# A change to a kernel

A Trainium2 kernel in raw Bass. Each change is traced through the code before it is run; then its result is given, and at the end why.

## The inputs

From the reference program:

~~~python
kernel_name = 'mk_gnn_ffn_d1_gnn_r8_f9ee32'
~~~

The reference program's inputs, by name, type and shape:

~~~text
x: float32 [6250, 256]
src: int32 [200000]
dst: int32 [200000]
edge_type_16: int32 [200000]
L0_gnn_relvectors: float32 [16, 256]
L0_gnn_w_ih: float32 [768, 256]
L0_gnn_w_hh: float32 [768, 256]
L0_gnn_b_ih: float32 [768]
L0_gnn_b_hh: float32 [768]
L0_ffn_Wg: float32 [256, 8]
L0_ffn_bg: float32 [8]
L0_ffn_W1: float32 [8, 256, 512]
L0_ffn_b1: float32 [8, 512]
L0_ffn_W2: float32 [8, 512, 256]
L0_ffn_b2: float32 [8, 256]
~~~

## The kernel

This version passes the check below. Parts that the changes do not touch are left out, as marked.

~~~python
from contextlib import ExitStack
from math import ceil, floor, sqrt
import numpy as np
import concourse.bass as bass
from concourse import mybir
F32 = mybir.dt.float32
BF16 = mybir.dt.bfloat16
F16 = mybir.dt.float16
F32R = mybir.dt.float32r
I32 = mybir.dt.int32
I16 = mybir.dt.int16
U8 = mybir.dt.uint8
# ... lines 13 to 15 left out
AX = mybir.AxisListType.X
ds = bass.ds
N, D, E, R = 6250, 256, 200000, 16
NE, H = 8, 512
KT = D // 128
# ... lines 21 to 26 left out
GC = 4
GE = GC * CH
GROUPS = 392
RT = -(-GROUPS // 128)
WIN = 48
# ... lines 32 to 44 left out
ZONES = [(0, 42, 2, 3, 42), (42, 58, 2, 4, 32), (58, 82, 2, 5, 24), (82, 102, 2, 6, 20), (102, 120, 2, 7, 18),
# ... lines 46 to 49 left out
GMAX = max(z[4] for z in ZONES)
# ... lines 51 to 54 left out
T = 2 * SUB
TILES = N // T
# ... lines 57 to 71 left out
BT = TILES // BANDS
TB = 256
RS = 6528
BLOCKS = (2 * N + NE * (TB - 1)) // TB
# ... lines 76 to 81 stand in the diff
        out += [(row, c, k, aw) for row in range(end - 1, first - 1, -1) for c in range(GC - k, -1, -k)]
    return out
def edge_batches():
    out, at = [], 0
    for first, end, k, aw, size in reversed(ZONES):
        n = (end - first) * GC // k
        assert n % size == 0 and size * aw <= 128 and first % 2 == 0
# ... lines 89 to 92 left out
BATCHED = edge_batches()
BATCHES = len(BATCHED)
BATCH_OF = [b for b, (_, size, _) in enumerate(BATCHED) for _ in range(size)]
LAST_OF = [first + size - 1 for first, size, _ in BATCHED]
def count_banks():
    out = []
    for first, size, aw in BATCHED:
        two = 2 * HIS * aw <= 512 and GROUPED[first][2] < GC
        at = first
# ... lines 102 to 119 left out
def group_cost(g):
    _, _, k, aw = GROUPED[g]
    size = BATCHED[BATCH_OF[g]][1]
# ... lines 123 to 125 left out
def plan():
# ... lines 127 to 130 left out
    for b in range(BATCHES):
        first = half[LAST_OF[b]] + 1
        end = half[BATCHED[b + 2][0]] if b + 2 < BATCHES else first + 4
# ... lines 134 to 139 left out
        at = 0
# ... lines 141 to 159 left out
HALF_OF, PIECE_AT, ADDED_AT, ORDER, BEGIN = plan()
READ = [h + 2 for h in BEGIN]
# ... lines 162 to 179 left out
    at = 0
# ... lines 181 to 187 left out
def bursts_of(h):
    out = []
    for g in groups_of(h):
        alone = len(BANKS[BANK_OF[g]]) == 1 and GROUPED[g][2] < GC
        before = out[-1][-1] if out else None
# ... lines 193 to 199 left out
def gather_turns(n, g):
# ... lines 201 to 204 left out
    first = sum(of < h for of in HALF_OF) + (len(bursts[0]) if bursts else 0)
# ... lines 206 to 215 left out
    for row in range(HEAD, GROUPS):
# ... lines 217 to 219 left out
    for n, (row, _, _, _) in enumerate(GROUPED):
# ... lines 221 to 227 left out
NROWC = 128
def shape_constants():
    ident = np.eye(128, dtype=np.float32)
    ramp = np.tile(np.concatenate([np.arange(WIN), np.arange(R), np.zeros(128 * len(WIDTHS))]).astype(np.float32), (128, 1))
    for n, aw in enumerate(WIDTHS):
        ramp[:, WIN + R + 128 * n:WIN + R + 128 * (n + 1)] = np.arange(128)[None, :] // aw == np.arange(128)[:, None]
    twice = np.tile(np.repeat(np.arange(IOTA), 2).astype(np.float16), (128, 1))
    row = np.arange(RT * 128)
# ... lines 236 to 238 left out
    for first, end, k, aw, _ in ZONES:
# ... lines 240 to 254 left out
    return ident, ramp, np.ascontiguousarray(cols), np.concatenate([twice, tri], axis=1)
def gnn_ffn_kernel(nc, x, src, dst, etype, rel, w_ih, w_hh, b_ih, b_hh, Wg, bg, W1, b1, W2, b2,
# ... lines 257 to 261 left out
    with ExitStack() as ctx:
        def sb(name, shape, dt=F32):
            return ctx.enter_context(nc.sbuf_tensor(name, shape, dt))
        def sem(name):
            return ctx.enter_context(nc.semaphore(name))
        ident = sb("ident", [128, 128])
# ... lines 268 to 276 left out
        rowc = sb("rowc", [128, NROWC])
# ... lines 278 to 298 left out
        dst_t = sb("dst_t", [128, GROUPS * GC], I16)
        typ_t = sb("typ_t", [128, GROUPS * GC], U8)
        base_i = sb("base_i", [1, GROUPS - HEAD], I32)
        group_i = sb("group_i", [GMAX, BATCHES], I32)
        group_f = sb("group_f", [GMAX, BATCHES])
# ... lines 304 to 306 left out
        ok = sb("ok", [128, 1])
        flag = sb("flag", [1, 1], I32)
        carry = sb("carry", [128, NE])
# ... lines 310 to 320 left out
        with ExitStack() as third:
            def late(name, shape, dt=F32):
                return third.enter_context(nc.sbuf_tensor(name, shape, dt))
# ... lines 324 to 326 left out
            xrows = late("xrows", [128, XR, 2, D + 1])
            gT = late("gT", [128, 2, HS, TB])
            gh = late("gh", [128, 2, HS, TB], F16)
            gl = late("gl", [128, 2, HS, TB], F16)
            xh = late("xh", [128, 2, KT, TB], F16)
            xl = late("xl", [128, 2, KT, TB], F16)
            yo = late("yo", [128, 2, 2, D])
            b2bc = late("b2bc", [128, NE, D])
# ... lines 335 to 341 stand in the diff
            nb = late("nb", [1, 8 * NE])
            nb_i = late("nb_i", [1, 2 * NE], I32)
        with ExitStack() as first:
            def early(name, shape, dt=F32):
                return first.enter_context(nc.sbuf_tensor(name, shape, dt))
# ... lines 347 to 349 left out
            wnat = early("wnat", [128, 2, 6, D])
            ones = early("ones", [128, 128])
            bias_rows = early("bias_rows", [44, 128])
# ... lines 353 to 403 left out
        wih_h = sb("wih_h", [128, KT, 3 * D], F32R)
        wih_l = sb("wih_l", [128, KT, 3 * D], F32R)
        whh_h = sb("whh_h", [128, KT, 3 * D], F32R)
        whh_l = sb("whh_l", [128, KT, 3 * D], F32R)
# ... lines 408 to 411 left out
        P = [ctx.enter_context(nc.psum_tensor(f"P{b}", [128, 512], F32)) for b in range(8)]
# ... lines 413 to 475 left out
        def zone_batches():
            at = 0
            for first, end, k, aw, size in ZONES:
                n = (end - first) * GC // (k * size)
                yield first, end, k, aw, size, slice(at, at + n)
                at += n
# ... lines 482 to 487 left out
        def _(sp):
# ... lines 489 to 517 left out
            sp.dma_start(bias_rows[0:32, :], b1.rearrange("e (s p) -> (e s) p", p=128)).then_inc(s_wnat, 16)
            sp.dma_start(bias_rows[32:38, :], b_ih.rearrange("(m p) -> m p", p=128)).then_inc(s_wnat, 16)
            sp.dma_start(bias_rows[38:44, :], b_hh.rearrange("(m p) -> m p", p=128)).then_inc(s_wnat, 16)
            sp.dma_start(rel_raw, rel).then_inc(s_rel, 16)
            sp.dma_start(wg[:, :, :], Wg.rearrange("(k p) e -> p k e", p=128)).then_inc(s_weights, 16)
            for j in range(2):
                sp.dma_start(bgb[:, j * NE:(j + 1) * NE], bg.rearrange("(a e) -> a e", a=1).to_broadcast([128, NE])).then_inc(s_weights, 16)
# ... lines 525 to 538 left out
            for first, end, k, aw, size, c in zone_batches():
                zone = base_dram[GC * first:GC * end].rearrange("(c g k) -> g c k", g=size, k=k)
                sp.dma_start(group_i[0:size, c].unsqueeze(2), zone[:, :, 0:1], allow_slow_non_contiguous=True).then_inc(s_groups, 16)
            tail = base_dram.rearrange("(n k) -> n k", k=GC)[HEAD:GROUPS, 0:1]
            sp.dma_start(base_i[0:1, :], tail.rearrange("n k -> k n"), allow_slow_non_contiguous=True).then_inc(s_groups, 16)
# ... lines 544 to 546 left out
            for e in range(NE):
                sp.dma_start(xs_dram[e * RS:e * RS + TB, :].rearrange("(j p) q -> p j q", p=128), pads).then_inc(s_init, 16)
# ... lines 549 to 564 left out
            for i in range(TILES):
# ... lines 566 to 585 left out
                        load_raw(job + 1)
                if i + 1 < TILES:
# ... lines 588 to 594 stand in the diff
            sp.wait_ge(x_stored, 16 * TILES)
# ... lines 596 to 602 stand in the diff
                                 b2.rearrange("e d -> (e d)").rearrange("(a n) -> a n", a=1).to_broadcast([128, NE * D])).then_inc(late_loaded, 16)
            for n in range(2):
                sp.wait_ge(y_added[n], 32 * ((BLOCKS + 1 - n) // 2))
        @block.gpsimd
        def _(pool):
            nc.gpsimd.memset(acc[:, :, :], 0.0).then_inc(s_zero, 1)
# ... lines 609 to 612 left out
            pool.wait_ge(s_tr, 3 * RT + 6)
            pool.wait_ge(s_bias, 1)
# ... lines 615 to 623 left out
            def scatter(i):
                pool.wait_ge(slots_ready, i + 1)
# ... lines 626 to 655 left out
            def earlier(b):
                return [pool.value_load(firsts[0:1, n * BLOCKS + b:n * BLOCKS + b + 1], min_val=32, max_val=16 * BLOCKS)
                        for n in range(min(b, 2))]
            before = earlier(0)
            for b in range(BLOCKS):
                pool.wait_ge(y_out, b + 1)
                for n in range(min(b, 2)):
                    pool.wait_ge(y_added[n], before[n])
# ... lines 664 to 668 left out
                if b + 1 < BLOCKS:
                    before = earlier(b + 1)
        @block.scalar
        def _(act):
            def out_table(q):
                n, r = divmod(q, RT)
                g = min(128, GROUPS - r * 128)
                act.wait_ge(s_tr, q + 1)
# ... lines 677 to 686 stand in the diff
                nc.scalar.activation(std[0:np_, c % 2, 0:nj], var[0:np_, c % 2, 0:nj], ACT.Sqrt, scale=DOWN * DOWN).then_inc(s_ln_std, 1)
            roots(0)
            for c in range(LN_CH + 1):
# ... lines 690 to 700 left out
                nc.scalar.activation(hs[0:np_, c * LN_J:c * LN_J + nj, 0:D], xc[0:np_, c % XB, 0:nj, :], ACT.Copy).then_inc(s_part1, 1)
# ... lines 702 to 706 left out
            def move_counts(n):
                act.wait_ge(counts_done, n + 1)
                nc.scalar.activation(cts[:, :], P[0][:, 256:256 + STEP_G * WIN], ACT.Copy).then_inc(cts_ready, 1)
            def move_group(g):
# ... lines 711 to 714 left out
                first, size, aw = BATCHED[b]
# ... lines 716 to 720 left out
                if n == 1:
                    nc.scalar.activation(amat[:, b % 2, :, s * aw:(s + 1) * aw],
                                         bank[:, 0:HIS * aw].rearrange("p (h w) -> p h w", w=aw), ACT.Copy).then_inc(a_moved, 1)
                else:
                    nc.scalar.activation(amat[:, b % 2, :, s * aw:(s + n) * aw].rearrange("p h (g w) -> p h g w", w=aw),
                                         bank[:, 0:n * HIS * aw].rearrange("p (g h w) -> p h g w", g=n, w=aw), ACT.Copy).then_inc(a_moved, n)
            def high_sums(b):
# ... lines 728 to 731 left out
                nc.scalar.activation(s_h[0:used, :], P[1 + 3 * (b % 2)][0:used, 0:D], ACT.Copy).then_inc(a_high, 1)
            def copy_hT(i):
# ... lines 734 to 736 left out
                nc.scalar.activation(h_h[:, :, :].rearrange("p k t -> p (k t)"), P[6][:, 0:KT * T], ACT.Copy, scale=DOWN).then_inc(hT_ready, 1)
# ... lines 738 to 762 left out
            def high_x2(i):
                act.wait_ge(x2_trans, i + 1)
                nc.scalar.activation(x2h[:, :, :].rearrange("p k t -> p (k t)"), P[5][:, 0:KT * T], ACT.Copy).then_inc(x2h_ready, 1)
            def high_weights(job):
# ... lines 767 to 771 left out
                nc.scalar.activation(parts[:, 0, :], raw[:, :], ACT.Copy, scale=(s1_up, s2_up)[job // NE]).then_inc(w_high, 1)
            def fast():
                act.wait_ge(s_small, 1)
# ... lines 775 to 780 stand in the diff
                        root(i)
                    if h + 4 in ADDED_AT:
# ... lines 783 to 797 left out
                    for i in stage_of(h, 8):
                        high_x2(i)
# ... lines 800 to 806 stand in the diff
                        nc.scalar.activation(cts[:, :], P[0][:, 256:256 + STEP_G * WIN], ACT.Copy).then_inc(g_cts, 1)
                    for i in range(b * BT, b * BT + BT):
# ... lines 809 to 817 left out
            paths(act, fast, general)
            def high_rows(b):
# ... lines 820 to 826 stand in the diff
                for q in range(2):
                    p = 2 * b + q
                    act.wait_ge(l1_done, p + 1)
                    for s in (2 * q, 2 * q + 1):
                        ins = nc.scalar.activation(gT[:, b % 2, s, :], P[2 + p % 3][:, (s % 2) * TB:(s % 2 + 1) * TB], ACT.Gelu,
# ... lines 832 to 845 left out
        def _(dve):
# ... lines 847 to 869 left out
            def coefficients(c):
# ... lines 871 to 876 left out
                nc.vector.scalar_tensor_tensor(nmr[0:np_, b, 0:nj], mv[0:np_, b, 0:nj, 0], -1.0, rstd[0:np_, b, 0:nj],
                                               ALU.mult, ALU.mult).then_inc(s_ln_coef, 1)
                dve.wait_ge(s_ln_coef, c + 1)
            def rest(c):
# ... lines 881 to 883 left out
                nc.vector.tensor_tensor(at[:, :, D:PD], xc[0:np_, c % XB, 0:nj, :], at[:, :, 0:D], ALU.subtract).then_inc(s_rest1, 1)
# ... lines 885 to 898 left out
            def bases():
# ... lines 900 to 914 left out
                nc.vector.tensor_reduce(vsum[:, :], viol[:, :, :].rearrange("p a b -> p (a b)"), AX, ALU.add).then_inc(s_viol, 1)
                link(nc.vector.tensor_tensor(lap_is[:, :, :], base_.unsqueeze(2).to_broadcast([128, RT * GC, LAPS]),
                                             laps.unsqueeze(1).to_broadcast([128, RT * GC, LAPS]), ALU.is_ge))
                link(nc.vector.tensor_reduce(lap[:, :, :].rearrange("p r c -> p (r c)"), lap_is[:, :, :], AX, ALU.add))
                link(nc.vector.tensor_tensor(lap[:, :, :], lap[:, :, :], each(lap_row), ALU.mult))
                link(nc.vector.tensor_tensor(lap[:, :, :], base4[:, :, :], lap[:, :, :], ALU.subtract))
                link(nc.vector.tensor_tensor(place[:, :, :], lap[:, :, :], each(off_row), ALU.add))
# ... lines 922 to 943 stand in the diff
                link(nc.vector.tensor_copy(wg3[:, :, 1, :], wg_rest[:, :, :]))
                link(nc.vector.tensor_tensor(wg3[:, :, 2, :], wg_rest[:, :, :], wg3[:, :, 1, :], ALU.subtract))
# ... lines 946 to 963 stand in the diff
            statistics(2)
            coefficients(1)
            statistics(3)
            coefficients(2)
            rest(0)
            edge_windows()
            rest(1)
# ... lines 971 to 976 left out
            rest(3)
# ... lines 978 to 980 left out
            rest(4)
            rest(5)
            rest(6)
# ... lines 984 to 990 stand in the diff
            def build(n):
                col = (HEAD + STEP_G * n) * GC
                nc.vector.tensor_tensor(targets_of(n % 2), per_pair(dst_t[:, col:col + SC], WIN), numbers(WIN), ALU.is_equal)
                nc.vector.tensor_tensor(types_of(onetype, n % 2),
                                        typ_t[:, col:col + SC].unsqueeze(2).to_broadcast([128, SC, R]),
                                        ramp[:, WIN:WIN + R].unsqueeze(1).to_broadcast([128, SC, R]), ALU.is_equal).then_inc(onehots, 1)
            places = {}
            def find_places(n):
                for g in range(STEP_G):
                    m = STEP_G * n + g
                    places[m] = dve.value_load(base_i[0:1, m:m + 1], min_val=RING0, max_val=RING0 + LIVE - 1)
            def add_sums(n):
                for g in range(STEP_G):
# ... lines 1004 to 1006 left out
                        dve.wait_ge(acc_added, m)
# ... lines 1008 to 1021 stand in the diff
                link(ins)
            def head_slots():
                dve.wait_ge(s_slots, 1)
                link(nc.vector.tensor_tensor(slot_at[:, :], P[4][:, 0:BATCHES], slot_less, ALU.add))
            def head_windows(pair, aw):
# ... lines 1027 to 1033 left out
                nc.vector.tensor_tensor(types_of(tone, pair % 2),
                                        typ_t[:, col:col + SC].unsqueeze(2).to_broadcast([128, SC, R]),
                                        ramp[:, WIN:WIN + R].unsqueeze(1).to_broadcast([128, SC, R]), ALU.is_equal).then_inc(a_windows, 1)
            def equal_to(buf, keys, row, size):
                shape = [128, 2, size, 2]
                of = keys[:, row * GC:(row + 1) * GC].rearrange("p (m t) -> p m t", t=2)
# ... lines 1040 to 1053 left out
            def low_sums(b):
# ... lines 1055 to 1060 left out
                nc.vector.tensor_tensor(s_l[0:used, :], P[1 + 3 * (b % 2)][0:used, D:PD], s_l[0:used, :], ALU.add).then_inc(a_low, 1)
            def head_add(b):
# ... lines 1063 to 1070 left out
                nc.vector.tensor_tensor(w, got, w, ALU.add).then_inc(a_added, 1)
            def take_sums(i, at, clear):
# ... lines 1073 to 1077 left out
                nc.vector.scalar_tensor_tensor(red_l[:, :, :], sums, DOWN, red_h[:, :, :], ALU.mult, ALU.subtract).then_inc(red_ready, 1)
# ... lines 1079 to 1081 left out
            def fast_sums(i):
# ... lines 1083 to 1088 left out
                if t >= BOUNDARY and ring_at == RING0:
                    over = acc[:, :, RING0 + LIVE:RING0 + LIVE + WIN]
                    first = acc[:, :, RING0:RING0 + WIN]
# ... lines 1092 to 1140 left out
            def low_x2(i):
                dve.wait_ge(x2h_ready, i + 1)
                nc.vector.tensor_tensor(x2l[:, :, :].rearrange("p k t -> p (k t)"), P[5][:, 0:KT * T],
                                        x2h[:, :, :].rearrange("p k t -> p (k t)"), ALU.subtract).then_inc(x2l_ready, 1)
            def choose(i):
# ... lines 1146 to 1161 left out
                nc.vector.tensor_tensor(mask[:, :, :], m12[:, 0, :, :], m12[:, 1, :, :], ALU.add).then_inc(mask_ready, 1)
            def number(i):
# ... lines 1164 to 1169 left out
                nc.vector.tensor_copy(slots[:, i % 2, :], slot_f[:, :]).then_inc(slots_ready, 1)
            def weight_max(job):
                dve.wait_ge(raw_loaded, 16 * (job + 1))
                nc.vector.tensor_reduce(wmax[:, job:job + 1], raw[:, :], AX, ALU.max, apply_absolute_value=True).then_inc(w_maxed, 1)
            def weight_tops():
# ... lines 1175 to 1177 left out
                nc.vector.tensor_reduce(wtops[:, 2:3], bias[:, 0:32], AX, ALU.max, apply_absolute_value=True).then_inc(w_tops, 1)
            def weight_diag():
# ... lines 1180 to 1183 left out
                nc.vector.tensor_scalar(wdiag[:, :], ident[0:3, 0:3], wtop[:, 0:1], None, ALU.mult).then_inc(w_diag, 1)
            def weight_scales():
# ... lines 1186 to 1194 left out
                nc.vector.tensor_scalar(z_down, wpow[:, 0:1], DOWN * 2.0 ** -14, None, ALU.mult)
                nc.vector.tensor_scalar(g_up, gbound[:, 3:4], 2.0 ** 15, None, ALU.mult)
                link(nc.vector.tensor_tensor(y_down, wpow[:, 1:2], gbound[:, 2:3], ALU.mult))
                nc.vector.tensor_scalar(y_down, y_down, 2.0 ** -29, None, ALU.mult).then_inc(w_scales, 1)
                dve.wait_ge(w_scales, 1)
            def low_weights(job):
# ... lines 1201 to 1212 stand in the diff
                    if s == 0 and 1 <= n <= NS:
                        add_sums(n - 1)
# ... lines 1215 to 1249 left out
                        residual(i)
                    for i in stage_of(h, 8):
# ... lines 1252 to 1257 stand in the diff
                        weight_tops()
                    if h == WJOBS + 4:
# ... lines 1260 to 1267 stand in the diff
                weight_tops()
                weight_diag()
                weight_scales()
                nc.vector.tensor_scalar_add(ramp_w[:, :], ramp[:, 0:WIN], float(T * RUNS[0][0][0])).then_inc(g_ramp, 1)
                moved = 1
                def window(v, s, n_ramp, column):
# ... lines 1274 to 1278 left out
                    nc.vector.tensor_scalar_add(ramp_w[:, :], ramp_w[:, :], float(WIN)).then_inc(g_ramp, 1)
                    dve.wait_ge(g_agg, v + 1)
                    win = acc[:, :, ds(column, WIN)]
                    for g in range(STEP_G):
# ... lines 1283 to 1285 left out
                        nc.vector.tensor_tensor(win, got, win, ALU.add).then_inc((g_half, g_added)[g], 1)
                    dve.wait_ge(g_added, v + 1)
                for b in range(BANDS):
                    runs = RUNS[b]
                    per_step = BW + len(runs)
                    with dve.Fori(0, STEPS // RING_S) as q:
# ... lines 1292 to 1294 left out
                        with dve.Fori(0, RING_S) as r:
                            s = q * RING_S + r
                            nc.vector.tensor_tensor(types_of(onetype, 0),
                                                    typ_t[:, ds(s * SC, SC)].unsqueeze(2).to_broadcast([128, SC, R]),
                                                    ramp[:, WIN:WIN + R].unsqueeze(1).to_broadcast([128, SC, R]), ALU.is_equal).then_inc(g_type, 1)
                            done = 0
                            for n, (first, _, windows) in enumerate(runs):
# ... lines 1302 to 1305 left out
                                after = runs[(n + 1) % len(runs)][0]
                                dve.wait_ge(g_ramp, s * per_step + (moved + done + n))
                                nc.vector.tensor_scalar_add(ramp_w[:, :], ramp_w[:, :],
                                                            float(T * (after - first) - WIN * windows)).then_inc(g_ramp, 1)
                    moved += STEPS * per_step
                    if b + 1 < BANDS:
                        dve.wait_ge(g_ramp, moved)
                        nc.vector.tensor_scalar_add(ramp_w[:, :], ramp_w[:, :],
                                                    float(T * (RUNS[b + 1][0][0] - runs[0][0]))).then_inc(g_ramp, 1)
# ... lines 1315 to 1330 left out
                    at = 0
                    for _, tiles, windows in runs:
# ... lines 1333 to 1383 stand in the diff
                nc.vector.tensor_scalar(firsts[:, :], brow_i[:, :], 32.0, None, ALU.max).then_inc(firsts_ready, 1)
            which = [None] * BLOCKS
            def take_w1(b):
                which[b] = dve.value_load(tab[0:1, BLOCKS + b:BLOCKS + b + 1], min_val=0, max_val=NE - 1)
                if b >= 2:
                    dve.wait_ge(gelu_done, 2 * (b - 1))
# ... lines 1390 to 1396 stand in the diff
                    dve.wait_ge(g_high, 2 * b + q + 1)
                    nc.vector.scalar_tensor_tensor(gl[:, b % 2, 2 * q:2 * q + 2, :], gT[:, b % 2, 2 * q:2 * q + 2, :], g_up,
                                                   gh[:, b % 2, 2 * q:2 * q + 2, :], ALU.mult, ALU.subtract).then_inc(g_low, 1)
            def give(b):
                dve.wait_ge(l2_done, b + 1)
                if b == 0:
                    dve.wait_ge(late_loaded, 16)
                if b >= 2:
# ... lines 1405 to 1411 stand in the diff
            low_rows(1)
            first_blocks()
            low_g(0)
            for b in range(BLOCKS):
                if b + 2 < BLOCKS:
                    low_rows(b + 2)
                    take_w1(b + 2)
                if b + 1 < BLOCKS:
                    low_g(b + 1)
# ... lines 1421 to 1431 stand in the diff
                    pe.wait_ge(s_natd, 1)
                for r in range(RT):
                    if q >= 4:
                        pe.wait_ge(s_tr_out, q - 3)
                    for j in range(GC):
# ... lines 1437 to 1456 stand in the diff
                        nc.tensor.matmul(P[0][:, f * STEP_G * WIN:(f + 1) * STEP_G * WIN], rels[:, part, f * 128:(f + 1) * 128],
                                         cts[:, :], start=(part == 0 and f == 0), stop=False)
# ... lines 1459 to 1577 left out
            def transpose_gru(i):
                pe.wait_ge(gru_ready, i + 1)
                if i:
                    pe.wait_ge(slots_ready, i)
# ... lines 1582 to 1609 left out
            def weight_transpose():
                pe.wait_ge(w_tops, 1)
                nc.tensor.transpose(P[5][0:3, 0:128], wtops[:, :], ident[:, :]).then_inc(w_trans, 1)
# ... lines 1613 to 1615 left out
            def fast():
                pe.wait_ge(s_small, 1)
                pe.wait_ge(s_groups, 16 * (len(ZONES) + 1) + 1)
                for first, end, k, aw, size, c in zone_batches():
                    ins = nc.tensor.matmul(P[4][:, c], to_slots[0:size, WIDTHS.index(aw), :], group_f[0:size, c], start=True, stop=True)
                ins.then_inc(s_slots, 1)
                next_counts(0)
# ... lines 1623 to 1628 stand in the diff
                        transpose_gru(i)
                    if bursts:
# ... lines 1631 to 1641 left out
                    of = max(len(bursts), 1)
# ... lines 1643 to 1660 left out
                        weight_spread()
                    if h == max(PIECE_AT):
# ... lines 1663 to 1669 stand in the diff
                for b in range(BANDS):
                    with pe.Fori(0, STEPS // RING_S) as q:
# ... lines 1672 to 1694 left out
                        score(i)
                        rank(i)
# ... lines 1697 to 1710 stand in the diff
            def weights(b, at, size):
                return flat_w[:, ds(which[b] * (4 * WCH) + at, size)]
            def layer1(b):
                which[b] = pe.value_load(tab[0:1, BLOCKS + b:BLOCKS + b + 1], min_val=0, max_val=NE - 1)
                pe.wait_ge(xl_ready, b + 1)
# ... lines 1716 to 1738 left out
            pe.wait_ge(tab_ready, 1)
# ... lines 1740 to 1767 left out
~~~

## The check

Each version is built for the chip and then run in the instruction-level simulator with its race detector on. The run must end, and the outputs must be finite and agree with the reference within bounds. A version can fail by a data race, a semaphore race, a deadlock, NaN or inf, wrong values, a read of memory that it has not written, or a refusal by the build. The simulator fills memory that was never written with NaN and refuses most reads of bytes that still belong to an earlier tile.

## Change 1, to the kernel above

~~~diff
--- before.py
+++ after.py
@@ -76,6 +76,7 @@
 XR = 6
 WCH = 1024
 WJOBS = 16
+GATE_BANKS = (6, 7, 2, 3, 4, 5)
 def edge_groups():
     out = []
     for first, end, k, aw, _ in reversed(ZONES):
@@ -335,7 +336,7 @@
             b1cur = late("b1cur", [128, 2, HS])
             le = late("le", [1, BLOCKS, NE])
             len_ = late("len", [1, BLOCKS, NE])
-            brow = late("brow", [1, 8, BLOCKS])
+            brow = late("brow", [1, 7, BLOCKS])
             firsts = late("firsts", [1, 2 * BLOCKS], I32)
             brow_i = late("brow_i", [1, 2 * BLOCKS], I32)
             tab = late("tab", [1, 2 * BLOCKS], I32)
@@ -588,7 +589,10 @@
                     sp.wait_ge(x2n_ready, i + 1)
                     sp.wait_ge(x_stored, 16 * (i + 1))
                     sp.dma_start(x1[:, :, :], node_rows(x, i + 1)).then_inc(x_loaded, 16)
+            def block_row(b):
+                return sp.value_load(tab[0:1, b:b + 1], min_val=0, max_val=NE * RS)
             sp.wait_ge(tab_ready, 1)
+            rows_at = [block_row(b) for b in range(2)]
             for n in range(2):
                 sp.wait_ge(scattered[n], 64 * ((TILES + 1 - n) // 2))
             sp.wait_ge(s_init, 16 * (NE + 1))
@@ -596,7 +600,7 @@
             for b in range(BLOCKS):
                 if b >= XR:
                     sp.wait_ge(y_added[b % 2], 32 * ((b - XR) // 2 + 1))
-                at = sp.value_load(tab[0:1, b:b + 1], min_val=0, max_val=NE * RS)
+                at = rows_at[b] if b < 2 else block_row(b)
                 sp.dma_start(xrows[:, b % XR, :, :], xs_dram[ds(at, TB), :].rearrange("(j p) q -> p j q", p=128)).then_inc(x_in[b % XR], 16)
                 if b == 1:
                     sp.dma_start(b2bc[:, :, :].rearrange("p e d -> p (e d)"),
@@ -677,10 +681,10 @@
                 o = (src_t, typ_t)[n][:, r * 128 * GC:(r * 128 + g) * GC].rearrange("p (g j) -> p g j", j=GC)
                 nc.scalar.activation(o, P[2 + q % 4][:, :].rearrange("p (j g) -> p g j", j=GC)[:, 0:g, :], ACT.Copy).then_inc(s_tr_out, 1)
             def out_weights(q):
-                act.wait_ge(s_tr, 3 * RT + q + 1)
+                act.wait_ge(s_tr, (2 if q < 2 else 3) * RT + q + 1)
                 w, m = (wih_h, whh_h)[q // 3], q % 3
                 nc.scalar.activation(w[:, :, m * 256:(m + 1) * 256],
-                                     P[(6, 7, 2, 3, 4, 5)[q]][:, :].rearrange("p (k m) -> p k m", k=KT), ACT.Copy).then_inc(s_tr_out, 1)
+                                     P[GATE_BANKS[q]][:, :].rearrange("p (k m) -> p k m", k=KT), ACT.Copy).then_inc(s_tr_out, 1)
             def roots(c):
                 np_, nj = chunk_rows(c)
                 act.wait_ge(s_ln_var, c + 1)
@@ -775,6 +779,8 @@
                 move_counts(0)
                 for h in range(ENDS):
                     n, s = divmod(h, 2)
+                    if h == 3:
+                        act.wait_ge(s_small, 3)
                     for i in stage_of(h, 2):
                         bias_hn(i)
                     for i in stage_of(h, 7):
@@ -800,7 +806,7 @@
                     if s == 1 and n + 1 < NS:
                         move_counts(n + 1)
             def general():
-                act.wait_ge(s_small, 1)
+                act.wait_ge(s_small, 3)
                 for b in range(BANDS):
                     with act.Fori(0, STEPS * BW) as v:
                         act.wait_ge(g_counts, v + (b * (STEPS * BW) + 1))
@@ -820,7 +826,7 @@
                 act.wait_ge(tx_done, b + 1)
                 if b >= 2:
                     act.wait_ge(l1_done, 2 * (b - 1))
-                nc.scalar.activation(xh[:, b % 2, :, :].rearrange("p k t -> p (k t)"), P[5][:, :], ACT.Copy).then_inc(xh_ready, 1)
+                nc.scalar.activation(xh[:, b % 2, :, :].rearrange("p k t -> p (k t)"), P[5 - 4 * (b % 2)][:, :], ACT.Copy).then_inc(xh_ready, 1)
             def gelu(b):
                 if b >= 2:
                     act.wait_ge(l2_done, b - 1)
@@ -922,22 +928,31 @@
                 nc.vector.tensor_copy(ident16[:, :], ident[:, :]).then_inc(s_base, 1)
                 dve.wait_ge(s_violb, 1)
                 link(nc.vector.tensor_scalar(ok[:, :], P[0][:, 0:1], 0.5, None, ALU.is_lt))
-                nc.vector.tensor_copy(flag[:, :], P[0][0:1, 0:1])
+                nc.vector.tensor_copy(flag[:, :], P[0][0:1, 0:1]).then_inc(s_flag, 1)
                 link(nc.vector.tensor_scalar(base_, base_, ok[:, 0:1], None, ALU.mult))
                 nc.vector.tensor_tensor(chunks, chunks, base_.unsqueeze(2).to_broadcast([128, RT * GC, CH]), ALU.subtract).then_inc(s_natd, 1)
             def targets():
                 for r in range(RT):
                     g = min(128, GROUPS - r * 128)
-                    dve.wait_ge(s_tr, 2 * RT + r + 1)
+                    dve.wait_ge(s_tr, 2 * RT + 2 + r + 1)
                     nc.vector.tensor_copy(dst_t[:, r * 128 * GC:(r * 128 + g) * GC].rearrange("p (g j) -> p g j", j=GC),
                                           P[2 + r % 4][:, :].rearrange("p (j g) -> p g j", j=GC)[:, 0:g, :]).then_inc(s_dst_out, 1)
-            def small_weights():
+            def small_relations():
                 dve.wait_ge(s_rel, 16)
                 link(nc.vector.tensor_scalar(rel_rest, rel_raw, UP, None, ALU.mult))
                 for part in range(PARTS):
                     link(nc.vector.tensor_copy(rels[0:R, part, :], rel_rest))
                     if part + 1 < PARTS:
                         link(nc.vector.tensor_tensor(rel_rest, rel_rest, rels[0:R, part, :], ALU.subtract))
+            def low_gates(jobs):
+                for q in jobs:
+                    dve.wait_ge(s_tr_out, 2 * RT + q + 1)
+                    (low_w, high_w), m = ((wih_l, wih_h), (whh_l, whh_h))[q // 3], q % 3
+                    ins = nc.vector.tensor_tensor(low_w[:, :, m * 256:(m + 1) * 256],
+                                                  P[GATE_BANKS[q]][:, :].rearrange("p (k m) -> p k m", k=KT),
+                                                  high_w[:, :, m * 256:(m + 1) * 256], ALU.subtract)
+                ins.then_inc(s_small, 1)
+            def small_weights():
                 dve.wait_ge(s_weights, 16 * 5)
                 link(nc.vector.tensor_copy(wg3[:, :, 0, :], wg[:, :, :]))
                 link(nc.vector.tensor_tensor(wg_rest[:, :, :], wg[:, :, :], wg3[:, :, 0, :], ALU.subtract))
@@ -946,18 +961,10 @@
                 nc.vector.tensor_scalar(bgb[:, :], bgb[:, :], UP, None, ALU.mult)
                 nc.vector.memset(ones3[:, :], 1.0)
                 nc.vector.tensor_copy(carry[:, :], rowc[:, 0:NE])
-                dve.wait_ge(s_tr_out, 2 * RT + 6)
-                for q in range(6):
-                    (low_w, high_w), m = ((wih_l, wih_h), (whh_l, whh_h))[q // 3], q % 3
-                    nc.vector.tensor_tensor(low_w[:, :, m * 256:(m + 1) * 256],
-                                            P[(6, 7, 2, 3, 4, 5)[q]][:, :].rearrange("p (k m) -> p k m", k=KT),
-                                            high_w[:, :, m * 256:(m + 1) * 256], ALU.subtract)
                 dve.wait_ge(s_bias, 1)
                 link(nc.vector.tensor_copy(bias[:, :], P[1][:, 0:44]))
                 link(nc.vector.tensor_tensor(half_rz[:, :], bihc[:, 0:4], bhhc[:, 0:4], ALU.add))
                 nc.vector.tensor_scalar(half_rz[:, :], half_rz[:, :], 0.5, None, ALU.mult).then_inc(s_small, 1)
-                dve.wait_ge(s_zero, 1)
-                dve.wait_ge(s_groups, 16 * (len(ZONES) + 1))
             statistics(0)
             statistics(1)
             coefficients(0)
@@ -984,7 +991,7 @@
             bases()
             targets()
             dve.wait_ge(s_tr_out, 2 * RT)
-            nc.vector.memset(ok[:, :], 0.0).then_inc(s_flag, 1)
+            dve.wait_ge(s_dst_out, RT)
             def lay_indices(n):
                 col = (HEAD + STEP_G * n) * GC
                 nc.vector.tensor_copy(idx[:, n % IDXR, :], src_t[:, col:col + SC]).then_inc(idx_ready, 1)
@@ -1008,14 +1015,17 @@
                     w = acc[:, :, ds(places[m], WIN)]
                     got = P[0][:, 0:KT * STEP_G * WIN].rearrange("p (k g n) -> p k g n", k=KT, g=STEP_G)[:, :, g, :]
                     nc.vector.tensor_tensor(w, got, w, ALU.add).then_inc(acc_added, 1)
+            def group_numbers():
+                dve.wait_ge(s_groups, 16 * (len(ZONES) + 1))
+                for first, end, k, aw, size, c in zone_batches():
+                    ins = nc.vector.tensor_copy(group_f[0:size, c], group_i[0:size, c])
+                ins.then_inc(s_groups, 1)
+                dve.wait_ge(s_zero, 1)
             def head_keys():
                 n = HEAD * GC
                 link(nc.vector.tensor_scalar(slo_i[:, :], src_t[:, 0:n], 127, None, ALU.bitwise_and))
                 nc.vector.tensor_copy(slo[:, :], slo_i[:, :])
                 link(nc.vector.tensor_tensor(comb[:, :], src_t[:, 0:n], slo_i[:, :], ALU.subtract))
-                for first, end, k, aw, size, c in zone_batches():
-                    ins = nc.vector.tensor_copy(group_f[0:size, c], group_i[0:size, c])
-                ins.then_inc(s_groups, 1)
                 for first, end, k, aw, size, c in zone_batches():
                     r = slice(GC * first, GC * end)
                     ins = nc.vector.scalar_tensor_tensor(comb[:, r], comb[:, r], aw / 128.0, dst_t[:, r], ALU.mult, ALU.add)
@@ -1201,12 +1211,48 @@
                 dve.wait_ge(w_high, job + 1)
                 nc.vector.scalar_tensor_tensor(parts[:, 1, :], raw[:, :], (s1_up, s2_up)[job // NE], parts[:, 0, :],
                                                ALU.mult, ALU.subtract).then_inc(w_low, 1)
+            late = [0]
+            def after(ins):
+                late[0] += 1
+                ins.then_inc(late_chain, 1)
+                dve.wait_ge(late_chain, late[0])
+            def tables():
+                first, lower, blocks = rowc[0:1, 0:NE], rowc[0:1, NE:NE + NE * NE], rowc[0:1, NE + NE * NE:NROWC]
+                lower = lower.rearrange("p (a b) -> p a b", a=NE)
+                dve.wait_ge(slots_ready, TILES)
+                n_e, n_b, cum = nb[:, 0:NE], nb[:, NE:2 * NE], nb[:, 2 * NE:3 * NE]
+                wide = len_[:, 0:NE, :]
+                after(nc.vector.tensor_tensor(n_e, carry[0:1, :], first, ALU.subtract))
+                after(nc.vector.tensor_scalar_add(nb_i[:, 0:NE], n_e, float(TB - 1)))
+                after(nc.vector.tensor_scalar(nb_i[:, NE:2 * NE], nb_i[:, 0:NE], 8, None, ALU.logical_shift_right))
+                after(nc.vector.tensor_copy(n_b, nb_i[:, NE:2 * NE]))
+                after(nc.vector.tensor_tensor(wide, lower, n_b.unsqueeze(1).to_broadcast([1, NE, NE]), ALU.mult))
+                after(nc.vector.tensor_reduce(cum, wide, AX, ALU.add))
+                shape = [1, BLOCKS, NE]
+                after(nc.vector.tensor_tensor(le[:, :, :], cum.unsqueeze(1).to_broadcast(shape), blocks.unsqueeze(2).to_broadcast(shape), ALU.is_le))
+                of, before, past, rest, row, which = [brow[:, n, :] for n in range(6)]
+                step = nb[:, 3 * NE:4 * NE]
+                nc.vector.memset(step, 0.0)
+                nc.vector.tensor_reduce(of, le[:, :, :], AX, ALU.add)
+                after(nc.vector.tensor_scalar(which, blocks, -float(TB), None, ALU.mult))
+                after(nc.vector.tensor_tensor(step[:, 0:NE - 1], carry[0:1, 1:NE], carry[0:1, 0:NE - 1], ALU.subtract))
+                after(nc.vector.scalar_tensor_tensor(step, n_b, float(TB), step, ALU.mult, ALU.add))
+                after(nc.vector.tensor_tensor(len_[:, :, :], le[:, :, :], step.unsqueeze(1).to_broadcast(shape), ALU.mult))
+                after(nc.vector.tensor_scalar(row, which, carry[0:1, 0:1], float(-TB), ALU.add, ALU.add))
+                nc.vector.tensor_scalar(past, of, float(NE) - 0.5, float(NE * RS), ALU.is_ge, ALU.mult)
+                after(nc.vector.tensor_reduce(before, len_[:, :, :], AX, ALU.add))
+                after(nc.vector.tensor_scalar(tab[:, BLOCKS:2 * BLOCKS], of, float(NE - 1), None, ALU.min))
+                after(nc.vector.tensor_tensor(row, row, before, ALU.add))
+                nc.vector.tensor_tensor(tab[:, 0:BLOCKS], row, past, ALU.max).then_inc(tab_ready, 1)
+                dve.wait_ge(tab_ready, 1)
             before_paths = count[0]
             def fast():
                 for n in range(LEAD):
                     lay_indices(n)
                 build(0)
-                small_weights()
+                small_relations()
+                low_gates((2, 3, 4))
+                group_numbers()
                 head_keys()
                 for h in range(ENDS):
                     n, s = divmod(h, 2)
@@ -1252,6 +1298,9 @@
                         second_norm(i, ORDER[i])
                     if h == 0:
                         head_slots()
+                    if h == 1:
+                        low_gates((0, 1, 5))
+                        small_weights()
                     if pass1_at(h) is not None:
                         weight_max(pass1_at(h))
                     if h == WJOBS + 3:
@@ -1260,8 +1309,13 @@
                         weight_diag()
                     if h == WJOBS + 5:
                         weight_scales()
+                tables()
             def general():
                 count[0] = before_paths
+                late[0] = 0
+                small_relations()
+                low_gates((2, 3, 4))
+                low_gates((0, 1, 5))
                 small_weights()
                 for job in range(WJOBS):
                     weight_max(job)
@@ -1333,51 +1387,14 @@
                         if windows * WIN > T * tiles:
                             link(nc.vector.memset(acc[:, :, at + T * tiles:at + windows * WIN], 0.0))
                         at += windows * WIN
+                tables()
             paths(dve, fast, general)
-            late = [0]
-            def after(ins):
-                late[0] += 1
-                ins.then_inc(late_chain, 1)
-                dve.wait_ge(late_chain, late[0])
-            def tables():
-                first, lower, blocks = rowc[0:1, 0:NE], rowc[0:1, NE:NE + NE * NE], rowc[0:1, NE + NE * NE:NROWC]
-                lower = lower.rearrange("p (a b) -> p a b", a=NE)
-                dve.wait_ge(slots_ready, TILES)
-                n_e, n_b, cum = nb[:, 0:NE], nb[:, NE:2 * NE], nb[:, 2 * NE:3 * NE]
-                wide = len_[:, 0:NE, :]
-                after(nc.vector.tensor_tensor(n_e, carry[0:1, :], first, ALU.subtract))
-                after(nc.vector.tensor_scalar_add(nb_i[:, 0:NE], n_e, float(TB - 1)))
-                after(nc.vector.tensor_scalar(nb_i[:, NE:2 * NE], nb_i[:, 0:NE], 8, None, ALU.logical_shift_right))
-                after(nc.vector.tensor_copy(n_b, nb_i[:, NE:2 * NE]))
-                after(nc.vector.tensor_tensor(wide, lower, n_b.unsqueeze(1).to_broadcast([1, NE, NE]), ALU.mult))
-                after(nc.vector.tensor_reduce(cum, wide, AX, ALU.add))
-                shape = [1, BLOCKS, NE]
-                after(nc.vector.tensor_tensor(le[:, :, :], cum.unsqueeze(1).to_broadcast(shape), blocks.unsqueeze(2).to_broadcast(shape), ALU.is_le))
-                of, before, past, rest, row, which = [brow[:, n, :] for n in range(6)]
-                step = nb[:, 3 * NE:4 * NE]
-                nc.vector.memset(step, 0.0)
-                nc.vector.tensor_reduce(of, le[:, :, :], AX, ALU.add)
-                after(nc.vector.tensor_scalar(which, blocks, -float(TB), None, ALU.mult))
-                after(nc.vector.tensor_tensor(step[:, 0:NE - 1], carry[0:1, 1:NE], carry[0:1, 0:NE - 1], ALU.subtract))
-                after(nc.vector.scalar_tensor_tensor(step, n_b, float(TB), step, ALU.mult, ALU.add))
-                after(nc.vector.tensor_tensor(len_[:, :, :], le[:, :, :], step.unsqueeze(1).to_broadcast(shape), ALU.mult))
-                after(nc.vector.tensor_scalar(row, which, carry[0:1, 0:1], float(-TB), ALU.add, ALU.add))
-                nc.vector.tensor_scalar(past, of, float(NE) - 0.5, float(NE * RS), ALU.is_ge, ALU.mult)
-                after(nc.vector.tensor_reduce(before, len_[:, :, :], AX, ALU.add))
-                after(nc.vector.tensor_scalar(tab[:, BLOCKS:2 * BLOCKS], of, float(NE - 1), None, ALU.min))
-                after(nc.vector.tensor_tensor(row, row, before, ALU.add))
-                nc.vector.tensor_tensor(tab[:, 0:BLOCKS], row, past, ALU.max).then_inc(tab_ready, 1)
-                dve.wait_ge(tab_ready, 1)
             def first_blocks():
                 n_b = nb[:, NE:2 * NE]
                 shape = [1, BLOCKS, NE]
-                blocks = rowc[0:1, NE + NE * NE:NROWC]
-                of, earlier, dead = brow[:, 0, :], brow[:, 6, :], brow[:, 7, :]
+                earlier = brow[:, 6, :]
                 after(nc.vector.tensor_tensor(len_[:, :, :], le[:, :, :], n_b.unsqueeze(1).to_broadcast(shape), ALU.mult))
-                nc.vector.tensor_scalar(dead, of, float(NE) - 0.5, None, ALU.is_ge)
                 after(nc.vector.tensor_reduce(earlier, len_[:, :, :], AX, ALU.add))
-                after(nc.vector.tensor_tensor(dead, dead, blocks, ALU.mult))
-                after(nc.vector.tensor_tensor(earlier, earlier, dead, ALU.max))
                 nc.vector.tensor_scalar_add(brow_i[:, 0:BLOCKS], earlier, 1.0)
                 after(nc.vector.tensor_copy(brow_i[:, BLOCKS:2 * BLOCKS], earlier))
                 after(nc.vector.tensor_scalar(brow_i[:, :], brow_i[:, :], 1, 5, ALU.logical_shift_right, ALU.logical_shift_left))
@@ -1390,7 +1407,7 @@
                 nc.vector.tensor_copy(b1cur[:, b % 2, :].unsqueeze(1), b1c[:, ds(which[b], 1), :]).then_inc(w1_ready, 1)
             def low_rows(b):
                 dve.wait_ge(xh_ready, b + 1)
-                nc.vector.tensor_tensor(xl[:, b % 2, :, :].rearrange("p k t -> p (k t)"), P[5][:, :],
+                nc.vector.tensor_tensor(xl[:, b % 2, :, :].rearrange("p k t -> p (k t)"), P[5 - 4 * (b % 2)][:, :],
                                         xh[:, b % 2, :, :].rearrange("p k t -> p (k t)"), ALU.subtract).then_inc(xl_ready, 1)
             def low_g(b):
                 for q in range(2):
@@ -1405,7 +1422,6 @@
                     dve.wait_ge(y_added[b % 2], 32 * (b // 2))
                 nc.vector.scalar_tensor_tensor(yo[:, b % 2, :, :], P[6 + b % 2][:, :].rearrange("p (j d) -> p j d", j=2), y_down,
                                                b2bc[:, ds(which[b], 1), :].to_broadcast([128, 2, D]), ALU.mult, ALU.add).then_inc(y_out, 1)
-            tables()
             take_w1(0)
             take_w1(1)
             low_rows(0)
@@ -1421,11 +1437,24 @@
                 give(b)
         @block.tensor
         def _(pe):
+            def turn_gates(wq):
+                n, m = divmod(wq, 3)
+                if wq >= 2:
+                    pe.wait_ge(s_dst_out, wq - 1)
+                for k in range(KT):
+                    for b in range(2):
+                        at = k * 256 + b * 128
+                        ins = nc.tensor.transpose(P[GATE_BANKS[wq]][:, at:at + 128], wnat[:, n, 2 * m + b, k * 128:(k + 1) * 128], ident[:, :])
+                ins.then_inc(s_tr, 1)
             q = 0
             for n in (1, 2, 0):
                 if n:
                     pe.wait_ge(s_natf, n)
                 else:
+                    pe.wait_ge(s_wnat, 16 * 5)
+                    turn_gates(0)
+                    turn_gates(1)
+                    nc.tensor.transpose(P[1][:, 0:44], bias_rows[:, :], ident[0:44, 0:44]).then_inc(s_bias, 1)
                     pe.wait_ge(s_ones, 1)
                     pe.wait_ge(s_viol, 1)
                     nc.tensor.matmul(P[0][:, 0:1], ones[:, :], vsum[:, :], start=True, stop=True).then_inc(s_violb, 1)
@@ -1437,20 +1466,9 @@
                         ins = nc.tensor.transpose(P[2 + q % 4][:, j * 128:(j + 1) * 128], nat[:, n, r, j * 128:(j + 1) * 128], ident[:, :])
                     ins.then_inc(s_tr, 1)
                     q += 1
-            pe.wait_ge(s_wnat, 16 * 5)
-            for n in range(2):
-                for m in range(3):
-                    wq = q - 3 * RT
-                    if wq >= 2:
-                        pe.wait_ge(s_dst_out, wq - 1)
-                    for k in range(KT):
-                        for b in range(2):
-                            at = k * 256 + b * 128
-                            ins = nc.tensor.transpose(P[(6, 7, 2, 3, 4, 5)[wq]][:, at:at + 128], wnat[:, n, 2 * m + b, k * 128:(k + 1) * 128], ident[:, :])
-                    ins.then_inc(s_tr, 1)
-                    q += 1
-            nc.tensor.transpose(P[1][:, 0:44], bias_rows[:, :], ident[0:44, 0:44]).then_inc(s_bias, 1)
-            pe.wait_ge(s_tr_out, q - RT)
+            for wq in range(2, 6):
+                turn_gates(wq)
+            pe.wait_ge(s_tr_out, 2 * RT + 6)
             def relations():
                 for part in range(PARTS):
                     for f in range(KT):
@@ -1623,6 +1641,8 @@
                 for h in range(ENDS):
                     n, s = divmod(h, 2)
                     bursts = bursts_of(h)
+                    if h == 3:
+                        pe.wait_ge(s_small, 3)
                     for i in stage_of(h, 0):
                         transpose_h(i)
                     for i in stage_of(h, 6):
@@ -1663,7 +1683,7 @@
                         pe.wait_ge(a_cons, BATCHES)
                         pe.nop(nofuse=True).then_inc(head_free, 1)
             def general():
-                pe.wait_ge(s_small, 1)
+                pe.wait_ge(s_small, 3)
                 pe.nop(nofuse=True).then_inc(head_free, 1)
                 weight_transpose()
                 weight_spread()
@@ -1697,14 +1717,14 @@
             paths(pe, fast, general)
             def turn(b):
                 pe.wait_ge(x_in[b % XR], 16 * (b // XR + 1))
-                if b:
-                    pe.wait_ge(xl_ready, b)
+                if b >= 2:
+                    pe.wait_ge(xl_ready, b - 1)
                 else:
                     pe.wait_ge(slots_ready, TILES)
                 for k in range(KT):
                     for j in range(2):
                         at = k * TB + j * 128
-                        ins = nc.tensor.transpose(P[5][:, at:at + 128], xrows[:, b % XR, j, k * 128:(k + 1) * 128], ident[:, :])
+                        ins = nc.tensor.transpose(P[5 - 4 * (b % 2)][:, at:at + 128], xrows[:, b % XR, j, k * 128:(k + 1) * 128], ident[:, :])
                 ins.then_inc(tx_done, 1)
             which = [None] * BLOCKS
             flat_w = w_all[:, :, :].rearrange("p e n -> p (e n)")
~~~

### Trace

1. The diff in order:
- `GATE_BANKS` names the tuple (6,7,2,3,4,5).
- `brow` goes from 8 rows to 7.
- SP loads block rows 0 and 1 before the `scattered` waits.
- `out_weights` gets a new `s_tr` threshold.
- ACT and PE wait `s_small` 3 at h == 3 and in `general`.
- `high_rows`, `low_rows` and `turn` alternate P5 and P1.
- `s_flag` moves to the flag copy.
- `targets` thresholds shift by 2.
- `small_weights` is split into `small_relations`, `low_gates` and `small_weights`.
- `group_numbers` takes the `s_groups` and `s_zero` waits.
- `tables()` moves to the end of both paths.
- `first_blocks` loses `dead`.
- PE issues gates 0 and 1 and the bias transpose before table n = 0.

2. `s_tr` with RT = 4. Tables n = 1, 2 give 1..8, `turn_gates(0)` and `(1)` give 9 and 10, n = 0 gives 11..14, and gates 2..5 give 15..18. `out_weights` waits 2*4+q+1 = 9, 10 for q = 0, 1, and 12+q+1 = 15..18 for q = 2..5. `targets` waits 8+2+r+1 = 11..14. Pool's 18 is still the last transpose. All thresholds match their producers.

3. Does the early gate work disturb `q`? `turn_gates` has its own `wq`, so table n = 0 still has q = 8..11, banks P2..P5 and waits `s_tr_out` 5..8, each the copy that emptied that bank. Gates 2..5 go to P2..P5 after `s_dst_out` 1..4. The closing wait was q-RT = 14 and is now 2*4+6 = 14.

4. Can PE block at `s_wnat` 80 before `s_violb`? The printed `bias_rows` DMAs on SP precede the `group_i` loads that need the bases. Lines 489 to 517 are left out, and no printed line makes these loads depend on DVE.

5. `s_flag`. The flag copy from P[0][0:1,0:1] now carries the increment itself, so the written word is complete when it fires. Formerly the signal came after `targets`. DVE now waits `s_dst_out` 4 and `s_tr_out` 8 itself. ACT and PE enter their paths after their own copies and after `s_tr_out` 14, and then wait `s_small` 1 (3 in `general`). Pool uses `idx_ready`. No printed consumer of `src_t` or `dst_t` relied on the flag alone.

6. `s_small` counts. Fast path: `low_gates((2,3,4))` gives 1, `low_gates((0,1,5))` gives 2, `small_weights` gives 3. The first waits `s_tr_out` 11, 12, 13; the second 9, 10, 14. All increments come from DVE, whose queue the Trainium skill's PSUM page calls strict FIFO. `rels` is link-waited before value 1, so PE's relation matmuls have it. General reaches the same total of 3.

7. Which PSUM data now stays live into h = 1? P5, P6, P7 (gates 5, 0, 1) and P1 (bias). PE starts at `s_small` 1 and first writes P4 (slots) and P0 (counts). P4 was emptied by job 4. Tile work uses P6 (`hT`) and P5 (`x2`), and head sums use `P[1 + 3 * (b % 2)]`, so batch 0 goes to P1. PE waits 3 at the top of h = 3. Would batch 0 write P1 at h = 1 or 2? The plan begins a batch at `half[LAST_OF[b]] + 1` or later, and batch 0 must first be counted. The half sizes and the burst banks are left out; the printed barrier is consistent with the plan but does not prove it.

8. Can h = 1 deadlock? DVE in halves 0 and 1 needs PE and ACT in those halves only, and these wait 3 only at h = 3. DVE's new waits (`s_weights` 80, `s_bias` 1, `s_tr_out` 14) come from completed setup work. The cycle does not close.

9. `group_numbers`: it waits the DMAs, writes `group_f`, adds 1, and PE waits that total before its slot matmul. `s_zero` is waited before the first `add_sums`. In `general` the direct `s_zero` wait is gone, while `win = acc[...]` is still read and added. Whether Pool's path waits its own memset is left out. This matters only if the flag sends the run to `general`, and the kernel is built around the fast path for drawn inputs.

10. `tables()` in both paths: `late[0] = 0` in `general` makes both arms end with the same `late_chain` value, so the `first_blocks` thresholds fit either. It still starts with `slots_ready` TILES, the former guard. `carry` was written in `small_weights`, ordered by the h = 1 call and by many later waits. The counter `late` is local to the DVE function, as before.

11. P5/P1 rotation. turn(0) takes P5 and turn(1) P1, both after `slots_ready` TILES. turn(2) waits `xl_ready` 1, meaning DVE finished P5 for block 0, which itself waited `xh_ready` 1. turn(3) waits 2, for P1. The last, b = 55, waits 54, for block 53 on P1. ACT and DVE index with the same b. Layer 1 uses P2..P4 and `give` reads P6/P7, so P1 does not collide; its tile-phase users lead into the final slots.

12. SP rows: `rows_at` reads `tab` after `tab_ready` 1 and `tab` is not rewritten. The xs_dram loads still come after `scattered` and `s_init`. Only two registers are held.

13. `brow` rows: `tables` uses 0..5 and `earlier` is 6, so seven suffice.

14. Removing `dead`: BLOCKS = (12500+2040)//256 = 56. Take L = 52 live blocks. Formerly dead block 54 waited for 54 previous blocks; now it waits for 52, giving `y_added` 32*26 on both semaphores. Could blocks 53 and 54 overlap? Yes: `give(b)` waits only for b-2. All dead blocks read pad rows at NE*RS. Do their adds touch common memory? A pad has a nonzero FFN result (biases), so a right answer needs its index dropped or sent off the output. Within one block two DMAs (32 counts) already go out, apparently under one wait. If pads were kept at distinct spare rows, adjacent dead blocks would meet there. The Trainium skill's DMA page warns that overlapping accumulates lose additions. The scatter lines 664 to 668 and the pad ids are left out, so this cannot be settled.

15. Semaphore side of step 14: block 52 waits 832 on both `y_added` semaphores before issue, and 53..55 repeat an already met threshold, as blocks inside one expert do. No ambiguous wait results.

16. Weighing: no printed line yields a certain fault. Remaining risks are pad accumulates of adjacent dead blocks, early use of P1 or P5..P7 before h = 3, and reuse of early memory under the later `small_weights` reads. The riskiest new access is DVE's read of P1/P5..P7 at h = 1, closed by `pe.wait_ge(s_small, 3)` at h = 3. The forecast is a pass, with a data race as the main alternative.

Verdict before the run: it passes the check (chance of passing: 75 in 100).

### Result

The version passed the check. It also gave the right result on a Trainium2 chip.

## Why change 1 passed

A near version failed with a data race:

~~~text
RaceCondition: Single-core race (core 0)
READ(dst_t) without proper synchronization with prior op WRITE(dst_t) which is DVE instruction #163, but this READ is only synchronized with DVE instructions through #161.
Prior Instruction I-10141 : DVE TensorCopy wait:S[s_tr]>=12 out=[dt.int16@dst_t_set+512:[[1568, 128], [1, 512]]] in=[dt.float32@P3_set:[[512, 128], [1, 128], [128, 4]]]  update:S[s_dst_out]++1
Current Instruction I-10163 : DVE TensorTensor out=[dt.float16@onehot_set:[[768, 128], [1, 384]]] in=[dt.int16@dst_t_set+920:[[1568, 128], [2, 4], [0, 48], [1, 2]], dt.float16@twice_set:[[784, 128], [0, 4], [1, 96]]] op=AluOpType.is_equal 
~~~

From that version to this one:

~~~diff
--- before.py
+++ after.py
@@ -992,4 +992,5 @@
             targets()
             dve.wait_ge(s_tr_out, 2 * RT)
+            dve.wait_ge(s_dst_out, RT)
             def lay_indices(n):
                 col = (HEAD + STEP_G * n) * GC
~~~

The easiest place to break was the `s_flag` move. The increment used to sit on `nc.vector.memset(ok[:, :], 0.0)`, issued after `targets()`. It now sits on the `flag` copy in `bases()`, before the four `dst_t` copies. On the fast path `build(0)` then reads `dst_t` on the same engine.

The near version had only `dve.wait_ge(s_tr_out, 2 * RT)`, which counts ACT copies. Its message names the pair. The write waits `s_tr` 12, which is r = 1 in `targets()`. The read is the `is_equal` in `build(0)`, ordered only through DVE #161 while the write is #163. #161 is likely the `chunks` subtract that raises `s_natd`, reached through PE's `s_tr`.

`dve.wait_ge(s_dst_out, RT)` supplies the missing order: each of the four copies adds 1, so 4 means all have completed. The rule comes from the message: a later DVE read needs a wait or an explicit drain that covers the write, and queue order is not enough for the checker. The earlier kernel was likely covered by a wait on `s_flag` in `paths`, whose body is left out.

The bank side holds through `pe.wait_ge(s_small, 3)` at h = 3, though the burst plan is not printed. The near version on a chip: not run.

The trace in hindsight. Step 5 decided it: it saw that the flag formerly came after `targets` and that "DVE now waits `s_dst_out` 4". It did not name the `build(0)` read as the access that needs this.

Step 5 is false in "No printed consumer of `src_t` or `dst_t` relied on the flag alone". `build(0)` reads `dst_t`, and with the flag moved and no `s_dst_out` wait it raced.

Steps 4, 7, 9 and 14 rested on left-out lines. The pass settles, for the tested inputs in the simulator, the P1 and P5 to P7 doubt of step 7 and the dead-block doubt of step 14. The chip's right result speaks for the tested inputs only. The `s_zero` doubt of step 9 stays open if `general` was not taken.

To carry over. When a semaphore increment moves to an earlier instruction, list every write between the old and new places and find, for each later reader, the same engine's included, a wait or an explicit drain that still covers it.
